# Filler matmuls on TensorE through the last attention steps and the attention tail

A Trainium2 kernel in raw Bass, reviewed for correctness before it was run.

## The reference

~~~python
import numpy as np
import jax
import jax.numpy as jnp
def _softmax(x, axis=-1):
    return jax.nn.softmax(x, axis=axis)
def _gelu(x):
    return jax.nn.gelu(x, approximate=True)
def _silu(x):
    return jax.nn.silu(x)
def _sigmoid(x):
    return jax.nn.sigmoid(x)
def _layernorm(x, axis=-1, eps=1e-05):
    m = jnp.mean(x, axis=axis, keepdims=True)
    v = jnp.var(x, axis=axis, keepdims=True)
    return (x - m) / jnp.sqrt(v + eps)
def _scatter_add(tgt, idx, src, axis=0):
    return tgt.at[idx].add(src)
def _segment_sum(src, seg, n):
    return jax.ops.segment_sum(src, seg, n)
kernel_name = 'mk_xattn_ffn_d1_seqx_r8_b7cc3f'
def setup_inputs(seed: int=0):
    np.random.seed(seed)
    _w = jnp.asarray
    def _rec_inputs():
        import jax
        import jax.numpy as jnp
        _rk = jax.random.key(seed)
        x = -0.0002928 + 1 * jax.random.normal(jax.random.fold_in(_rk, 1), (64, 64, 128), jnp.float32)
        _lenS = 64 - jax.random.randint(jax.random.fold_in(_rk, 7), (64,), 0, max(1, 64 // 4) + 1, jnp.int32)
        _lenS2 = 64 - jax.random.randint(jax.random.fold_in(_rk, 8), (64,), 0, max(1, 64 // 4) + 1, jnp.int32)
        _ctx_1024P = jax.random.normal(jax.random.fold_in(_rk, 11), (64, 16, 128), jnp.float32)
        _ctx_1024c = jax.random.dirichlet(jax.random.fold_in(_rk, 511), 0.3 * jnp.ones((16,), jnp.float32), (64, 64))
        _ctx_1024t = jnp.einsum('bsk,bkd->bsd', _ctx_1024c, _ctx_1024P)
        _ctx_1024t = _ctx_1024t * jax.lax.rsqrt(jnp.mean(jnp.square(_ctx_1024t)) + 1e-12) * 0.953939
        ctx_1024 = -1.39393e-06 + 0.999914 * (_ctx_1024t + 0.3 * jax.random.normal(jax.random.fold_in(_rk, 611), (64, 64, 128), jnp.float32))
        _validS = jnp.arange(64)[None, :] < _lenS[:, None]
        _validS2 = jnp.arange(64)[None, :] < _lenS2[:, None]
        _causal = jnp.tril(jnp.ones((64, 64), dtype=bool))
        mask_1x1xSxS2_ik0 = jnp.where(jnp.broadcast_to(_validS2[0:1, None, None, :], (1, 1, 64, 64)), 0, 1).astype(jnp.int32)
        return (x, ctx_1024, mask_1x1xSxS2_ik0)
    x, ctx_1024, mask_1x1xSxS2_ik0 = _rec_inputs()
    def _L0_xattn_setup():
        import jax, jax.numpy as jnp
        import numpy as np
        import math
        B, S, D, H = (2, 256, 128, 16)
        DK = D // H
        def _split_heads(x):
            b, s, _ = x.shape
            return x.reshape(b, s, H, DK).transpose(0, 2, 1, 3)
        key = jax.random.key(seed)
        ks = jax.random.split(key, 12)
        xavier = math.sqrt(6.0 / (D + D))
        inp = {'query': jax.random.normal(ks[0], (B, S, D), jnp.float32), 'key': jax.random.normal(ks[1], (B, S, D), jnp.float32), 'value': jax.random.normal(ks[2], (B, S, D), jnp.float32), 'mask': jnp.tril(jnp.ones((S, S), jnp.int32))[None, None], 'Wq': jax.random.uniform(ks[3], (D, D), jnp.float32, -xavier, xavier), 'bq': jnp.zeros((D,), jnp.float32), 'Wk': jax.random.uniform(ks[4], (D, D), jnp.float32, -xavier, xavier), 'bk': jnp.zeros((D,), jnp.float32), 'Wv': jax.random.uniform(ks[5], (D, D), jnp.float32, -xavier, xavier), 'bv': jnp.zeros((D,), jnp.float32), 'Wo': jax.random.uniform(ks[6], (D, D), jnp.float32, -xavier, xavier), 'bo': jnp.zeros((D,), jnp.float32)}
        return inp
    _L0_xattn_all = _L0_xattn_setup()
    _L0_xattn_in = {k: v for k, v in _L0_xattn_all.items() if k in ('Wq', 'bq', 'Wk', 'bk', 'Wv', 'bv', 'Wo', 'bo')}
    del _L0_xattn_all
    def _L0_ffn_setup():
        import jax, jax.numpy as jnp
        import numpy as np
        B, S, D, F, E = (4, 256, 128, 512, 8)
        LN_EPS = 1e-05
        key = jax.random.key(seed)
        ks = jax.random.split(key, 6)
        sc = 0.02
        return {'x': jax.random.normal(ks[0], (B, S, D), dtype=jnp.float32), 'Wr': jax.random.normal(ks[1], (D, E), dtype=jnp.float32) * sc, 'br': jnp.zeros((E,), jnp.float32), 'ln_g': jnp.ones((D,), jnp.float32), 'ln_b': jnp.zeros((D,), jnp.float32), 'W1': jax.random.normal(ks[2], (E, D, F), dtype=jnp.float32) * sc, 'b1': jnp.zeros((E, F), jnp.float32), 'W2': jax.random.normal(ks[3], (E, F, D), dtype=jnp.float32) * sc, 'b2': jnp.zeros((E, D), jnp.float32)}
    _L0_ffn_all = _L0_ffn_setup()
    _L0_ffn_in = {k: v for k, v in _L0_ffn_all.items() if k in ('Wr', 'br', 'ln_g', 'ln_b', 'W1', 'b1', 'W2', 'b2')}
    del _L0_ffn_all
    return {'x': x, 'ctx_1024': ctx_1024, 'mask_1x1xSxS2_ik0': mask_1x1xSxS2_ik0, 'L0_xattn_Wq': _L0_xattn_in['Wq'], 'L0_xattn_bq': _L0_xattn_in['bq'], 'L0_xattn_Wk': _L0_xattn_in['Wk'], 'L0_xattn_bk': _L0_xattn_in['bk'], 'L0_xattn_Wv': _L0_xattn_in['Wv'], 'L0_xattn_bv': _L0_xattn_in['bv'], 'L0_xattn_Wo': _L0_xattn_in['Wo'], 'L0_xattn_bo': _L0_xattn_in['bo'], 'L0_ffn_Wr': _L0_ffn_in['Wr'], 'L0_ffn_br': _L0_ffn_in['br'], 'L0_ffn_ln_g': _L0_ffn_in['ln_g'], 'L0_ffn_ln_b': _L0_ffn_in['ln_b'], 'L0_ffn_W1': _L0_ffn_in['W1'], 'L0_ffn_b1': _L0_ffn_in['b1'], 'L0_ffn_W2': _L0_ffn_in['W2'], 'L0_ffn_b2': _L0_ffn_in['b2']}
def reference(x, ctx_1024, mask_1x1xSxS2_ik0, L0_xattn_Wq, L0_xattn_bq, L0_xattn_Wk, L0_xattn_bk, L0_xattn_Wv, L0_xattn_bv, L0_xattn_Wo, L0_xattn_bo, L0_ffn_Wr, L0_ffn_br, L0_ffn_ln_g, L0_ffn_ln_b, L0_ffn_W1, L0_ffn_b1, L0_ffn_W2, L0_ffn_b2):
    import jax
    import jax.numpy as jnp
    def _L0_xattn_ref(query, key, value, mask, Wq, bq, Wk, bk, Wv, bv, Wo, bo):
        import jax, jax.numpy as jnp
        import numpy as np
        import math
        B, S, D, H = (2, 256, 128, 16)
        DK = D // H
        def _split_heads(x):
            b, s, _ = x.shape
            return x.reshape(b, s, H, DK).transpose(0, 2, 1, 3)
        q = _split_heads(query @ Wq.T + bq)
        k = _split_heads(key @ Wk.T + bk)
        v = _split_heads(value @ Wv.T + bv)
        scale = 1.0 / math.sqrt(DK)
        scores = jnp.einsum('bhqd,bhkd->bhqk', q, k) * scale
        scores = jnp.where(mask == 0, jnp.float32(-1000000000.0), scores)
        attn = jax.nn.softmax(scores, axis=-1)
        out = jnp.einsum('bhqk,bhkd->bhqd', attn, v)
        out = out.transpose(0, 2, 1, 3).reshape(query.shape[0], -1, D)
        return out @ Wo.T + bo
    def _L0_ffn_ref(x, Wr, br, ln_g, ln_b, W1, b1, W2, b2):
        import jax, jax.numpy as jnp
        import numpy as np
        B, S, D, F, E = (4, 256, 128, 512, 8)
        LN_EPS = 1e-05
        tokens_shape = x.shape[:-1]
        xt = x.reshape(-1, x.shape[-1])
        router_logits = xt @ Wr + br
        router_probs = jax.nn.softmax(router_logits, axis=-1)
        gates = jnp.max(router_probs, axis=-1, keepdims=True)
        idx = jnp.argmax(router_probs, axis=-1)
        onehot = jax.nn.one_hot(idx, E, dtype=xt.dtype)
        mu = jnp.mean(xt, axis=-1, keepdims=True)
        var = jnp.mean(jnp.square(xt - mu), axis=-1, keepdims=True)
        xn = (xt - mu) * jax.lax.rsqrt(var + LN_EPS) * ln_g + ln_b
        h = jnp.einsum('te,td,edf->tf', onehot, xn, W1) + b1[idx]
        h = jax.nn.relu(h)
        y = jnp.einsum('te,tf,efd->td', onehot, h, W2) + b2[idx]
        y = y * gates
        return y.reshape(tokens_shape + (y.shape[-1],))
    x = x + _L0_xattn_ref(_layernorm(x, axis=-1), ctx_1024, ctx_1024, mask_1x1xSxS2_ik0, L0_xattn_Wq, L0_xattn_bq, L0_xattn_Wk, L0_xattn_bk, L0_xattn_Wv, L0_xattn_bv, L0_xattn_Wo, L0_xattn_bo)
    x = x + _L0_ffn_ref(_layernorm(x, axis=-1), L0_ffn_Wr, L0_ffn_br, L0_ffn_ln_g, L0_ffn_ln_b, L0_ffn_W1, L0_ffn_b1, L0_ffn_W2, L0_ffn_b2)
    return x
_drawn_inputs = setup_inputs
def setup_inputs(seed=0):
    import zlib
    import numpy as np
    out = dict(_drawn_inputs(seed))
    spreads = {'L0_xattn_bq': (0.0, 0.29),
     'L0_xattn_bk': (0.0, 0.8),
     'L0_xattn_bv': (0.0, 0.1),
     'L0_xattn_bo': (0.0, 0.1),
     'L0_ffn_br': (0.0, 0.449),
     'L0_ffn_ln_g': (1.0, 0.6),
     'L0_ffn_ln_b': (0.0, 0.8),
     'L0_ffn_b1': (0.0, 0.8),
     'L0_ffn_b2': (0.0, 0.543)}
    factors = {'L0_ffn_Wr': 3.242, 'L0_ffn_W1': 5.657, 'L0_ffn_W2': 4.48}
    for name, (base, spread) in spreads.items():
        noise = np.random.default_rng([zlib.crc32(name.encode()), seed]).standard_normal(out[name].shape)
        drawn = base * np.exp(spread * noise) if base else spread * noise
        out[name] = jnp.asarray(drawn.astype(out[name].dtype))
    for name, factor in factors.items():
        out[name] = (out[name] * factor).astype(out[name].dtype)
    return out
~~~

## The kernel before

This version passed the check below.

Parts that the change does not touch are left out, as marked.

~~~python
from contextlib import ExitStack
import numpy as np
import concourse.bass as bass
from concourse import mybir
F32, BF16, I32 = mybir.dt.float32, mybir.dt.bfloat16, mybir.dt.int32
ALU = mybir.AluOpType
ACT = mybir.ActivationFunctionType
AX = mybir.AxisListType
NB, S, D, H = 64, 64, 128, 16
DK = D // H
E, F = 8, 512
T = NB * S
P = 128
NP = T // P
FC = F // P
SLOTS = (T + E * (P - 1)) // P
MORE = SLOTS - E
TE = T + P
DUMMY = T
EPS = 1e-5
MASKED = -1e9
RW = D + 4
OW = E + D
RT = OW + 5
WP = F + FC * D + FC + D
GP = 4
NG = NP // GP
UNITS = [(0, 3)] + [(GP * g + 3, GP) for g in range(NG - 2)] + [(NP - 5, 2), (NP - 3, 3)]
NU = len(UNITS)
UR = 4
FIRST = -10
def wait(eng, sem, value):
    if value > 0:
        eng.wait_ge(sem, value)
def group_ops(step):
    early = {("k", 0): -4, ("k", 1): 0, ("v", 0): None, ("v", 1): None, ("q", 0): 0}
    ops = [("q0", 0)] if step == -2 else []
    return ops + [(name, g) for name, lead in (("q", 2), ("k", 5), ("v", 4), ("xnT", 3)) for g in range(NG)
                  if step == early.get((name, g), GP * g - lead)]
def unit_steps(u):
    first, n = UNITS[u]
    last = first + n - 1
    at = dict(xb=last, onT=last + 2, o0=last + 3, o1=last + 4, scale=last + 5, pick=last + 6, ranks=last + 9)
    if u == 0:
        at.update(xb=last + 3, onT=last + 3, o0=last + 4)
    if u == NU - 4:
        at.update(pick=last + 5, ranks=last + 6)
    if u == NU - 3:
        at.update(o1=last + 3, scale=last + 4, pick=last + 4, ranks=last + 5)
    return at
def unit_at(step, name):
    return next((u for u in range(NU) if unit_steps(u)[name] == step), None)
def unit_of(p):
    return next(u for u, (first, n) in enumerate(UNITS) if first <= p < first + n)
def part(u, m):
    n = UNITS[u][1]
    half = 2 if n == GP or u == NU - 1 else n
    return range(0, half) if m == 0 else range(half, n)
def group_at(step, lead):
    g, rest = divmod(step + lead, GP)
    return g if rest == 0 and 0 <= g < NG else None
BANK = {("r", NU - 4): 7, ("o1", NU - 3): 7, ("onT", NU - 2): 7, ("o0", NU - 2): 7, ("onT", NU - 1): 7, ("o0", NU - 1): 7,
        ("r", NU - 2): 3, ("r", NU - 1): 3}
GROUP_BANK = {("k", 0): 3}
def bank_of(name, u):
    return BANK.get((name, u), 6)
def fill_order():
    bank = {3: [], 6: [], 7: []}
    for i in range(FIRST, NP):
        if 0 <= i - 2 < NP:
            bank[6].append(("pv", i - 2))
        if 0 <= i < 2:
            bank[6].append(("v", i))
        if 2 <= i < 5:
            bank[6].append(("weights", i - 2))
        for name, u in (("r", unit_at(i, "ranks")), ("o0", unit_at(i, "o0")), ("o1", unit_at(i, "o1")), ("onT", unit_at(i, "onT"))):
            if u is not None and (name != "o1" or len(part(u, 1))):
                bank[bank_of(name, u)].append((name, u))
        for key in group_ops(i):
            bank[GROUP_BANK.get(key, 7)].append(key)
    for key in (("pv", NP - 2), ("onT", NU - 1), ("pv", NP - 1), ("o0", NU - 1), ("onT1", NU - 1), ("r", NU - 2), ("o1", NU - 1),
                ("r", NU - 1)):
        bank[bank_of(*key)].append(key)
    return {key: n + 1 for b in bank for n, key in enumerate(bank[b])}
def build(nc, x, xT, ctxT, mask, wa, wb, wc, wpk, out):
    rows = nc.dram_tensor("rows_dram", [E * TE + P, RW], F32).ap()
    fills = fill_order()
    with ExitStack() as ctx:
        def sb(name, shape, dt=F32):
            return ctx.enter_context(nc.sbuf_tensor(name, shape, dt))
        def sem(name):
            return ctx.enter_context(nc.semaphore(name))
        Wa = sb("Wa", [P, D + 6])
        Wb = sb("Wb", [P, 2 * D])
        Wc = sb("Wc", [P, E + 2 * D + 2 * E + D + E])
        Wk, bk, bq, bv, bo, gcol, bcol = Wa[:, 0:D], *(Wa[:, D + n:D + n + 1] for n in range(6))
        Wq, Wv = Wb[:, 0:D], Wb[:, D:2 * D]
        Wox, Wo, Wr = Wc[:, 0:OW], Wc[:, OW:OW + D], Wc[:, OW + D:OW + D + E]
        bo_r, br_r = Wc[:, OW + D + E:2 * OW + D + E], Wc[:, 2 * OW + D + E:2 * OW + D + 2 * E]
        Wrc = sb("Wrc", [P, E])
        idle = sb("idle", [P, 512], BF16)
        bqs = sb("bqs", [P, 1])
        bo_e = sb("bo_e", [P, OW])
        ident = sb("ident", [P, P])
        eye2 = sb("eye2", [P, 2, S], BF16)
        before = sb("before", [P, P], BF16)
        ones = sb("ones", [P, P], BF16)
        avg = sb("avg", [P, P])
        hm16 = sb("hm16", [P, H])
        hmask = sb("hmask", [P, 4])
        upoff = sb("upoff", [P, E])
        desc = sb("desc", [P, E])
        maski = sb("maski", [P, S], I32)
        maskf = sb("maskf", [P, S])
        rowany = sb("rowany", [P, 1])
        pen = sb("pen", [P, 4, S], BF16)
        empty = sb("empty", [P, RW])
        half = sb("half", [P, 2])
        X = sb("X", [P, NP, D])
        XT = sb("XT", [P, T])
        C = sb("C", [P, T])
        st1 = sb("st1", [P, 4, 6])
        mv1 = sb("mv1", [P, 2, GP, 2])
        ve1 = sb("ve1", [P, 2, GP])
        rs1 = sb("rs1", [P, 2, GP])
        nm1 = sb("nm1", [P, 2, GP])
        xn = sb("xn", [P, 2, GP, D])
        xnT = sb("xnT", [P, GP * P])
        QT = sb("QT", [P, 2, GP * P])
        KT = sb("KT", [P, 2, GP * P])
        Kb = sb("Kb", [P, 3, 4, P])
        VB = sb("VB", [P, 3, 2 * GP, H // 2, 2, DK + 1])
        Pr = sb("Pr", [P, 2, H * S])
        mx = sb("mx", [P, 2, H])
        PT = sb("PT", [P, 2, H * S])
        rsum = sb("rsum", [P, 2, H])
        On = sb("On", [P, 8, D])
        OT = sb("OT", [P, GP * P])
        xb = sb("xb", [P, 2, GP, OW])
        row = sb("row", [P, UR, GP, RT])
        st2 = sb("st2", [P, GP, 6])
        mv2 = sb("mv2", [P, 2, GP, 2])
        ve2 = sb("ve2", [P, 2, GP, 2])
        lgm = sb("lgm", [P, 2, GP, E])
        lg = sb("lg", [P, 2, GP, E])
        lmx = sb("lmx", [P, 2, GP])
        lsub = sb("lsub", [P, 2, GP, E])
        lex = sb("lex", [P, 2, GP, E])
        lsum = sb("lsum", [P, 2, GP])
        cand = sb("cand", [P, 2, GP, E])
        cmx = sb("cmx", [P, 2, GP])
        oh = sb("oh", [P, 2, GP + 1, E], BF16)
        pt2 = sb("pt2", [P, 2, GP, E])
        posi = sb("posi", [P, UR, GP], I32)
        cnt = sb("cnt", [1, E])
        cnti = sb("cnti", [1, E], I32)
        ends = sb("ends", [1, E], I32)
        blki = sb("blki", [1, E], I32)
        blk = sb("blk", [1, 4, E])
        sl = sb("sl", [1, MORE, E])
        le = sb("le", [1, MORE, E])
        lc = sb("lc", [1, MORE, E])
        se = sb("se", [1, MORE])
        sc_ = sb("sc_", [1, MORE])
        siota = sb("siota", [1, MORE])
        sr = sb("sr", [1, MORE])
        sr2 = sb("sr2", [1, MORE])
        slotf = sb("slotf", [1, 2, MORE])
        slot = sb("slot", [1, 2, MORE], I32)
        R, NW, LA, NA = 10, 3, 2, 2
        xh = sb("xh", [P, 3, P])
        WA = sb("WA", [P, E, WP])
        WR = sb("WR", [P, NW, WP])
        G = sb("G", [P, R, RW])
        xg = sb("xg", [P, 2, P])
        hT = sb("hT", [P, 2, F])
        yb = sb("yb", [P, 2, D])
        ot = sb("ot", [P, R, D])
        ps = ctx.enter_context(nc.psum_tensor("ps", [P, 8, 512], F32))
        psS = ps[:, 0:4, 0:4 * S]
        psPV = ps[:, 6, 0:H * (DK + 1)]
        s_wa, s_wb, s_wc, s_mask = (sem(f"w_in_{n}") for n in "abcm")
        s_we = sem("w_in_experts")
        s_empty, s_last = sem("empty_row"), sem("last_block_emptied")
        s_end = sem("expert_ends")
        s_const, s_cdve, s_tab = sem("consts"), sem("dve_consts"), sem("table_steps")
        s_idle, s_vz, s_hm = sem("idle_operand"), sem("v_zeroed"), sem("head_mask")
        s_bqs, s_pen, s_wrc, s_bo = sem("bqs_ready"), sem("penalty_ready"), sem("router_weights"), sem("output_bias")
        x_in = [sem(f"x_in{g}") for g in range(NG)]
        t_in = [sem(f"xT_in{g}") for g in range(NG)]
        c_in = [sem(f"c_in{g}") for g in range(NG)]
        filled = {b: sem(f"bank{b}_filled") for b in (3, 4, 5, 6, 7)}
        freed = {b: sem(f"bank{b}_read") for b in (3, 4, 5, 6, 7)}
        s_st1, s_ag1, s_ve1, s_rs1, s_nm1, s_xn = (sem(n) for n in (
            "ln1_stats", "ln1_moments", "ln1_var_eps", "ln1_rstd", "ln1_shift", "xn"))
        s_kb, s_xb, s_s, s_mx, s_sub, s_p = (sem(n) for n in (
            "k_blocks", "x_plus_bo", "scores", "row_max", "softmax_shift", "probs"))
        s_rc, s_st2, s_ag2, s_ve2, s_rs2, s_nm2 = (sem(n) for n in (
            "row_sums", "ln2_stats", "ln2_moments", "ln2_var_eps", "ln2_rstd", "ln2_shift"))
        s_lgm, s_lg, s_lmx, s_lsub, s_cand, s_cmx, s_oh, s_seen, s_lex, s_ls, s_gate, s_pt2, s_pos, s_tok = (sem(n) for n in (
            "scaled_logits", "logits", "top_logit", "logits_shifted", "candidates", "first_candidate", "one_hot", "seen",
            "gate_exp", "gate_sum", "gate", "place_parts", "places", "token_ids"))
        r_out = [sem(f"row_out{u}") for u in range(UR)]
        s_tot, s_slot = sem("totals"), sem("slot_table")
        b_xh, b_w1, b_w2 = sem("b_normed"), sem("b_w1_staged"), sem("b_w2_staged")
        g_in = [sem(f"rows_in{u}") for u in range(R)]
        o_out = [sem(f"result_out{u}") for u in range(R)]
        p_out = [sem(f"padding_out{e}") for e in range(E)]
        b_tx, b_xg, b_up = sem("b_transposed"), sem("b_xT"), sem("b_up")
        b_ra, b_rd = sem("b_relu_act"), sem("b_relu_dve")
        b_dn, b_y, b_o = sem("b_down"), sem("b_y"), sem("b_result")
        block = ctx.enter_context(nc.Block())
        def nth(*key):
            return fills[key]
        def last_o(u):
            return "o1" if len(part(u, 1)) else "o0"
        def await_filled(eng, name, u):
            eng.wait_ge(filled[bank_of(name, u)], nth(name, u))
        def await_read(eng, name, u):
            eng.wait_ge(freed[bank_of(name, u)], nth(name, u))
        def groups_of(u):
            first, n = UNITS[u]
            return range(first // GP, (first + n - 1) // GP + 1)
        def o_ps(u, m):
            return ps[:, bank_of(f"o{m}", u), 0:3 * OW].rearrange("p (k c) -> p k c", c=OW)
        def r_ps(u):
            return ps[:, bank_of("r", u), 0:E * UNITS[u][1]]
        def rows_out(u):
            return 16 * sum(UNITS[w][1] for w in range(u % UR, u + 1, UR))
        def weights(s):
            return WA[:, s, :] if s < E else WR[:, s % NW, :]
        def w1_of(s, c):
# ... lines 233 to 292 left out
        def _(pool):
# ... lines 294 to 364 left out
            def head_blocks(p):
# ... lines 366 to 369 left out
                g.tensor_tensor(out=Kb[:, p % 3, :, :],
                                in0=KT[:, p // GP % 2, c:c + P][:, None, :].to_broadcast([P, 4, P]),
                                in1=hmask[:, :, None].to_broadcast([P, 4, P]), op=ALU.mult).then_inc(s_kb, 1)
            for i in range(FIRST, NP - 3):
                for gr in range(NG):
                    if i == GP * gr - (8 if gr < 2 else 6):
# ... lines 376 to 381 left out
                if (u := unit_at(i - 1, "scale")) is not None:
                    rstd2(u)
                    token_ids(u)
                if 0 <= i + 2 < NP:
                    head_blocks(i + 2)
                if (u := unit_at(i, "xb")) is not None:
                    base_rows(u)
                for u, (first, n) in enumerate(UNITS[:NU - 5]):
                    k = i - (first + n - 1 + 11)
                    if 0 <= k < n:
                        send(u, [k])
            head_blocks(NP - 1)
            send(NU - 5, [0, 1, 2, 3])
            send(NU - 4, [0])
# ... lines 396 to 417 left out
        def _(act):
# ... lines 419 to 447 left out
            def evict_q(gr, lo, hi):
# ... lines 449 to 451 left out
                a.activation(QT[:, gr % 2, lo:hi], ps[:, 7, lo:hi], ACT.Identity, bias=bqs[:, 0:1], scale=scale).then_inc(freed[7], 1)
            for i in range(FIRST, NP):
                if 0 <= i - 1 < NP:
                    copy_p(i - 1)
                if i == 0:
# ... lines 457 to 461 left out
                if (u := unit_at(i, "onT")) is not None:
                    copy_o(u, "onT", range(UNITS[u][1]))
                if 0 <= i < NP:
                    act.wait_ge(s_sub, i + 1)
                    wait(act, s_pen, 3 if i == 0 else 0)
# ... lines 467 to 491 left out
                if (u := unit_at(i, "pick")) is not None and u < NU - 2:
                    gate_exp(u)
            copy_p(NP - 1)
            copy_o(NU - 1, "onT", part(NU - 1, 0))
            gate_exp(NU - 2)
# ... lines 497 to 525 left out
        def _(dve):
# ... lines 527 to 634 left out
            def attn_consts():
# ... lines 636 to 642 left out
                v.tensor_scalar(pen[:], maskf[:, None, :].to_broadcast([P, 4, S]), -1.0, -MASKED, ALU.add, ALU.mult).then_inc(s_pen, 1)
            for i in range(FIRST, NP):
                if 0 <= i < NP:
                    dve.wait_ge(s_s, i + 1)
                    v.tensor_reduce(out=mx[:, i % 2, :], in_=psS.rearrange("p g (i k) -> p g i k", k=S), axis=AX.X,
                                    op=ALU.max).then_inc(s_mx, 1)
                if 0 <= i - 2 < NP:
                    normalise(i - 2)
                if 0 <= i < NP:
                    dve.wait_ge(s_mx, i + 1)
                    wait(dve, filled[5], i - 1)
# ... lines 654 to 716 left out
                for u in range(NU - 1):
                    if i == unit_steps(u)["o1" if len(part(u, 1)) else "o0"]:
                        var_eps2(u)
            normalise(NP - 2)
            scale_logits(NU - 2)
            pick(NU - 2)
            one_hot(NU - 2)
            normalise(NP - 1)
            gate(NU - 2)
            residual(NU - 1, 0)
# ... lines 727 to 748 left out
                dve.wait_ge(s_tab, base + k[0])
            dve.wait_ge(s_tot, 1)
            v.tensor_copy(ends[:], ps[0:1, 7, 0:E]).then_inc(s_end, 1)
            link(v.tensor_tensor(out=cnt[:], in0=ps[0:1, 7, 0:E], in1=upoff[0:1, :], op=ALU.add))
            link(v.tensor_copy(cnti[:], cnt[:]))
            link(v.tensor_scalar(blki[:], cnti[:], P.bit_length() - 1, None, ALU.arith_shift_right))
            link(v.tensor_scalar(blk[:, 0, :], blki[:], 1, -1, ALU.max, ALU.add))
            for n, d in enumerate((1, 2, 4)):
                link(v.tensor_copy(blk[:, n + 1, 0:d], blk[:, n, 0:d]))
                link(v.tensor_tensor(out=blk[:, n + 1, d:E], in0=blk[:, n, d:E], in1=blk[:, n, 0:E - d], op=ALU.add))
            cum = blk[:, 3:4, :].to_broadcast([1, MORE, E])
            link(v.tensor_tensor(out=le[:], in0=cum, in1=sl[:], op=ALU.is_le))
            link(v.tensor_reduce(out=se[:], in_=le[:], axis=AX.X, op=ALU.add))
            link(v.tensor_tensor(out=lc[:], in0=le[:], in1=cum, op=ALU.mult))
            link(v.tensor_reduce(out=sc_[:], in_=lc[:], axis=AX.X, op=ALU.max))
            link(v.tensor_tensor(out=sr[:], in0=siota[:], in1=sc_[:], op=ALU.subtract))
            link(v.tensor_scalar(sr2[:], sr[:], float(P), None, ALU.mult))
            link(v.scalar_tensor_tensor(out=sr[:], in0=se[:], scalar=float(TE), in1=sr2[:], op0=ALU.mult, op1=ALU.add))
            link(v.tensor_scalar(slotf[:, 1, :], sr[:], float(E * TE), None, ALU.min))
            link(v.tensor_scalar(slotf[:, 0, :], se[:], float(E - 1), None, ALU.min))
            v.tensor_copy(slot[:], slotf[:]).then_inc(s_slot, 1)
            dve.wait_ge(s_slot, 1)
            dve.wait_ge(s_we, 128)
            def expert_of(s):
                return dve.value_load(slot[0:1, 0, s - E:s - E + 1], min_val=0, max_val=E - 1)
            def stage_w2(s, ex):
                wait(dve, b_dn, s - NW + 1)
                wait(dve, b_ra, NA * (s - NW + 1))
                v.tensor_copy(WR[:, s % NW:s % NW + 1, F:WP], WA[:, bass.ds(ex, 1), F:WP]).then_inc(b_w2, 1)
            def norm(t):
                q = t % R
                dve.wait_ge(g_in[q], 16 * (t // R + 1))
                wait(dve, b_tx, t - 2)
                v.tensor_scalar(xh[:, t % 3, :], G[:, q, 0:D], G[:, q, D + 3:D + 4], G[:, q, D:D + 1],
                                ALU.mult, ALU.add).then_inc(b_xh, 1)
            norm(0)
            norm(1)
            norm(2)
            for s in range(SLOTS + 1):
                if s < SLOTS:
                    dve.wait_ge(b_up, s + 1)
                    wait(dve, b_dn, s - 1)
                    for c in range(NA, FC):
                        v.tensor_scalar(hT[:, s % 2, P * c:P * c + P], h_ps(s, c), b1_of(s, c), 0.0,
                                        ALU.add, ALU.max).then_inc(b_rd, 1)
                    if E <= s + 2 < SLOTS:
                        ex = expert_of(s + 2)
                    if s + 3 < SLOTS:
                        norm(s + 3)
                if s >= 1:
                    t = s - 1
                    q = t % R
                    wait(dve, o_out[q], 16 * (t // R))
                    dve.wait_ge(b_dn, t + 1)
                    v.tensor_tensor(out=yb[:, t % 2, :], in0=ps[:, 6 + t % 2, 0:D], in1=b2_of(t), op=ALU.add).then_inc(b_y, 1)
                    dve.wait_ge(b_y, t + 1)
                    v.scalar_tensor_tensor(out=ot[:, q, :], in0=yb[:, t % 2, :], scalar=G[:, q, D + 2:D + 3],
                                           in1=G[:, q, 0:D], op0=ALU.mult, op1=ALU.add).then_inc(b_o, 1)
                if E <= s + 2 < SLOTS:
                    stage_w2(s + 2, ex)
        @block.tensor
        def _(pe):
            mm = nc.tensor.matmul
            def spin(n):
                for _ in range(n):
                    mm(ps[:, 0, :], idle[:, 0:P], idle[:], start=True, stop=True, skip_group_check=True)
            def project_v(gr, bank):
                for b in range(2 * GP):
                    for h2 in range(2):
                        last = mm(ps[64 * h2:64 * h2 + 64, bank, 64 * b:64 * b + 64],
                                  C[:, GP * P * gr + 64 * b:GP * P * gr + 64 * b + 64],
                                  Wv.rearrange("p (j t d) -> p j t d", t=2, d=DK)[:, :, h2, :],
                                  start=True, stop=True, skip_group_check=True)
                last.then_inc(filled[bank], 1)
            def attend(p):
                pe.wait_ge(freed[4], p + 1)
                pe.wait_ge(freed[5], p + 1)
                pe.wait_ge(freed[6 if p < 2 * GP else 7], nth("v", p // GP))
                wait(pe, freed[6], nth("pv", p) - 1)
                for j in range(H // 2):
                    for b in range(2):
                        last = mm(psPV[64 * b:64 * b + 64, 18 * j:18 * j + 18],
                                  PT[:, p % 2, 128 * j + 64 * b:128 * j + 64 * b + 64],
                                  VB[:, p // GP % 3, 2 * (p % GP) + b, j, :, :].rearrange("p a b -> p (a b)"),
                                  start=True, stop=True, skip_group_check=True)
                last.then_inc(filled[6], 1)
            def transpose_p(p):
                pe.wait_ge(s_p, p + 1)
                for m in range(2):
                    wait(pe, freed[4 + m], p)
                    for j in range(4):
                        last = nc.tensor.transpose(ps[:, 4 + m, 128 * j:128 * j + 128],
                                                   Pr[:, p % 2, 128 * (4 * m + j):128 * (4 * m + j) + 128], ident[:])
                    last.then_inc(filled[4 + m], 1)
            def claim(name, u):
                wait(pe, freed[bank_of(name, u)], nth(name, u) - 1)
            def transpose_o(u, name, ks):
                claim(name, u)
                for k in ks:
                    p = UNITS[u][0] + k
                    pe.wait_ge(freed[6], nth("pv", p))
                    last = nc.tensor.transpose(ps[:, bank_of(name, u), P * (k - ks[0]):P * (k - ks[0]) + P], On[:, p % 8, :], ident[:])
                last.then_inc(filled[bank_of(name, u)], 1)
            def project_o(u, m):
                if not len(part(u, m)):
                    return
                first = UNITS[u][0]
                for gr in groups_of(u):
                    pe.wait_ge(t_in[gr], 16)
                await_read(pe, "onT1" if u == NU - 1 and m == 1 else "onT", u)
                claim(f"o{m}", u)
                for n, k in enumerate(part(u, m)):
                    o = o_ps(u, m)[:, n, :]
                    mm(o, OT[:, P * k:P * k + P], Wox, start=True, stop=False, skip_group_check=True)
                    last = mm(o[:, 0:E], XT[:, P * (first + k):P * (first + k + 1)], Wrc[:],
                              start=False, stop=True, skip_group_check=True)
                last.then_inc(filled[bank_of(f"o{m}", u)], 1)
            def rank(u):
                n = UNITS[u][1]
                wait(pe, s_const, 17 if u == 0 else 0)
                pe.wait_ge(s_oh, u + 1)
                wait(pe, s_seen, u)
                wait(pe, s_sub, NP if bank_of("r", u) == 3 else 0)
                claim("r", u)
                for k in range(n):
                    mm(r_ps(u)[:, E * k:E * n].rearrange("p (k e) -> p k e", e=E), ones[:],
                       oh[:, u % 2, k:k + 1, :].to_broadcast([P, n - k, E]), start=(k == 0), stop=False, skip_group_check=True)
                mm(r_ps(u), before[:], oh[:, u % 2, 1:n + 1, :].rearrange("p k e -> p (k e)"),
                   start=False, stop=True, skip_group_check=True).then_inc(filled[bank_of("r", u)], 1)
            pe.wait_ge(s_idle, 1)
            spin(14)
            for i in range(FIRST, NP):
                if 0 <= i < NP:
                    q, c = i // GP % 2, P * (i % GP)
                    pe.wait_ge(freed[7], nth("q" if i else "q0", i // GP))
                    pe.wait_ge(s_kb, i + 1)
                    wait(pe, s_sub, i)
                    wait(pe, s_pen, 3 if i == 0 else 0)
                    wait(pe, s_const, 9 if i == 0 else 0)
                    for j in (0, 2, 1, 3):
                        m = j // 2
                        mm(psS[:, j, :], eye2[64 * m:64 * m + 64].rearrange("p a b -> p (a b)"),
                           pen[64 * m:64 * m + 64].rearrange("p a b -> p (a b)"), start=True, stop=False, skip_group_check=True)
                    for j in range(4):
                        for b in range(2):
                            last = mm(psS[64 * b:64 * b + 64, j, :],
                                      QT[32 * j:32 * j + 32, q, c + 64 * b:c + 64 * b + 64],
                                      Kb[32 * j:32 * j + 32, i % 3, :, 64 * b:64 * b + 64],
                                      start=False, stop=True, skip_group_check=True)
                    last.then_inc(s_s, 1)
                if 0 <= i - 2 < NP:
                    attend(i - 2)
                if 0 <= i - 1 < NP:
                    transpose_p(i - 1)
                if 0 <= i < 2:
                    wait(pe, freed[6], nth("v", i) - 1)
                    project_v(i, 6)
                if i == 2:
                    pe.wait_ge(s_const, 11)
                    pe.wait_ge(s_wc, 16)
                    pe.wait_ge(freed[6], nth("weights", 0) - 1)
                    mm(ps[:, 6, 0:E], avg[:], Wr, start=True, stop=True).then_inc(filled[6], 1)
                if i == 3:
                    pe.wait_ge(freed[6], nth("weights", 1) - 1)
                    mm(ps[:, 6, 0:E], Wo, Wrc[:], start=True, stop=True).then_inc(filled[6], 1)
                if i == 4:
                    pe.wait_ge(freed[6], nth("weights", 2) - 1)
                    mm(ps[:, 6, 0:OW], bv.to_broadcast([P, P]), Wox, start=True, stop=False, skip_group_check=True)
                    mm(ps[:, 6, 0:E], bo.to_broadcast([P, P]), Wrc[:], start=False, stop=True, skip_group_check=True).then_inc(filled[6], 1)
                if (u := unit_at(i, "ranks")) is not None:
                    rank(u)
                if (u := unit_at(i, "o0")) is not None:
                    project_o(u, 0)
                if (u := unit_at(i, "o1")) is not None:
                    project_o(u, 1)
                if (u := unit_at(i, "onT")) is not None:
                    transpose_o(u, "onT", range(UNITS[u][1]))
                for name, gr in (op for op in group_ops(i) if op[0] in ("q0", "q")):
                    lo, hi = (0, P) if name == "q0" else (P if gr == 0 else 0, GP * P)
                    spin(3 if name == "q0" else 0)
                    wait(pe, s_wb, 16 if gr == 0 else 0)
                    wait(pe, freed[7], nth(name, gr) - 1)
                    mm(ps[:, 7, lo:hi], Wq, xnT[:, lo:hi], start=True, stop=True).then_inc(filled[7], 1)
                for gr in (g for name, g in group_ops(i) if name == "k"):
                    pe.wait_ge(c_in[gr], 16)
                    wait(pe, s_wa, 16 if gr == 0 else 0)
                    bank = GROUP_BANK.get(("k", gr), 7)
                    wait(pe, freed[bank], nth("k", gr) - 1)
                    mm(ps[:, bank, :], Wk, C[:, GP * P * gr:GP * P * (gr + 1)], start=True, stop=True).then_inc(filled[bank], 1)
                for gr in (g for name, g in group_ops(i) if name == "v"):
                    wait(pe, freed[7], nth("v", gr) - 1)
                    project_v(gr, 7)
                for gr in (g for name, g in group_ops(i) if name == "xnT"):
                    wait(pe, s_const, 5 if gr == 0 else 0)
                    spin(7 if gr == 0 else 0)
                    wait(pe, freed[7], nth("xnT", gr) - 1)
                    for k in range(GP):
                        pe.wait_ge(s_xn, GP * gr + k + 1)
                        last = nc.tensor.transpose(ps[:, 7, P * k:P * k + P], xn[:, gr % 2, k, :], ident[:])
                    last.then_inc(filled[7], 1)
            attend(NP - 2)
            transpose_p(NP - 1)
            transpose_o(NU - 1, "onT", part(NU - 1, 0))
            attend(NP - 1)
            project_o(NU - 1, 0)
            transpose_o(NU - 1, "onT1", part(NU - 1, 1))
            rank(NU - 2)
            project_o(NU - 1, 1)
            spin(12)
            rank(NU - 1)
            pe.wait_ge(s_seen, NU)
            await_read(pe, "o0", NU - 1)
            mm(ps[0:1, 7, 0:E], ones[:, 0:1], oh[:, NU % 2, 0, :], start=True, stop=True).then_inc(s_tot, 1)
            spin(30)
            pe.wait_ge(s_we, 128)
            for s in range(-1, SLOTS + 1):
                if s + 1 < SLOTS:
                    t = s + 1
                    pe.wait_ge(b_xh, t + 1)
                    wait(pe, b_xg, t - 1)
                    nc.tensor.transpose(ps[:, 4 + t % 2, 0:P], xh[:, t % 3, :], ident[:]).then_inc(b_tx, 1)
                if 0 <= s < SLOTS:
                    wait(pe, b_w1, s - E + 1)
                    pe.wait_ge(b_xg, s + 1)
                    wait(pe, b_ra, NA * (s - 1))
                    wait(pe, b_rd, (FC - NA) * (s - 1))
                    for c in range(FC):
                        last = mm(h_ps(s, c), w1_of(s, c), xg[:, s % 2, :], start=True, stop=True)
                    last.then_inc(b_up, 1)
                if s >= 1:
                    t = s - 1
                    wait(pe, b_y, t - 1)
                    wait(pe, b_w2, t - E + 1)
                    for c in range(FC):
                        if c < NA:
                            pe.wait_ge(b_ra, NA * t + c + 1)
                        else:
                            pe.wait_ge(b_rd, (FC - NA) * t + c - NA + 1)
                        last = mm(ps[:, 6 + t % 2, 0:D], hT[:, t % 2, P * c:P * c + P], w2_of(t, c),
                                  start=(c == 0), stop=(c == FC - 1))
                    last.then_inc(b_dn, 1)
_NAMES = ["x", "xT", "ctxT", "mask", "wa", "wb", "wc", "wpk"]
def kernel(**inputs):
    import concourse.bacc as bacc
    from concourse.bass_utils import run_bass_kernel_spmd
    a = {n: np.asarray(v) for n, v in inputs.items()}
    g = "L0_xattn_"
    f = "L0_ffn_"
    laid = {
        "x": a["x"].reshape(T, D), "xT": a["x"].reshape(T, D).T, "ctxT": a["ctx_1024"].reshape(T, D).T,
        "mask": np.tile(a["mask_1x1xSxS2_ik0"].reshape(S, S), (2, 1)),
        "wa": np.concatenate([a[g + "Wk"].T] + [v[:, None] for v in (
            a[g + "bk"], a[g + "bq"], a[g + "bv"], a[g + "bo"], a[f + "ln_g"], a[f + "ln_b"])], axis=1),
        "wb": np.concatenate([a[g + "Wq"].T, a[g + "Wv"].T], axis=1),
        "wc": np.concatenate([
            np.zeros((P, E), np.float32), a[g + "Wo"].T, a[g + "Wo"], a[f + "Wr"], np.zeros((P, E), np.float32),
            np.broadcast_to(a[g + "bo"], (P, D)), np.broadcast_to(a[f + "br"], (P, E))], axis=1),
        "wpk": np.concatenate([
            a[f + "W1"],
            a[f + "W2"].reshape(E, FC, P, D).transpose(0, 2, 1, 3).reshape(E, P, F),
            a[f + "b1"].reshape(E, FC, P).transpose(0, 2, 1),
            np.broadcast_to(a[f + "b2"][:, None, :], (E, P, D))], axis=2),
    }
    nc = bacc.Bacc("TRN2", target_bir_lowering=False, num_devices=1)
    arrays, aps = {}, []
    for n in _NAMES:
        arrays[f"in_{n}"] = np.ascontiguousarray(laid[n])
        aps.append(nc.dram_tensor(f"in_{n}", arrays[f"in_{n}"].shape, mybir.dt.from_np(arrays[f"in_{n}"].dtype),
                                  kind="ExternalInput").ap())
    out = nc.dram_tensor("out_0", (T, D), F32, kind="ExternalOutput").ap()
    build(nc, *aps, out)
    r = run_bass_kernel_spmd(nc, [arrays], core_ids=[0])
    return r.results[0]["out_0"].reshape(NB, S, D)
~~~

## The change

TensorE has idle gaps in the last five attention steps and in the tail that leads to the router totals, because it waits there on the softmax and copy chains of the other engines. The change issues short bursts of dummy matmuls with `spin` in those gaps: three at the end of each step from `LAST` to `NP - 2`, and two to seven between the tail operations. The array clock should then stay at its full rate into the expert phase. The dummy results are never read and the bursts touch no semaphore.

~~~diff
--- before.py
+++ after.py
@@ -28,8 +28,9 @@
 UNITS = [(0, 3)] + [(GP * g + 3, GP) for g in range(NG - 2)] + [(NP - 5, 2), (NP - 3, 3)]
 NU = len(UNITS)
 UR = 4
 FIRST = -10
+LAST = NP - 5
 def wait(eng, sem, value):
     if value > 0:
         eng.wait_ge(sem, value)
 def group_ops(step):
@@ -945,15 +946,21 @@
                     for k in range(GP):
                         pe.wait_ge(s_xn, GP * gr + k + 1)
                         last = nc.tensor.transpose(ps[:, 7, P * k:P * k + P], xn[:, gr % 2, k, :], ident[:])
                     last.then_inc(filled[7], 1)
+                spin(3 if LAST <= i < NP - 1 else 0)
+            spin(2)
             attend(NP - 2)
+            spin(7)
             transpose_p(NP - 1)
             transpose_o(NU - 1, "onT", part(NU - 1, 0))
+            spin(2)
             attend(NP - 1)
             project_o(NU - 1, 0)
+            spin(3)
             transpose_o(NU - 1, "onT1", part(NU - 1, 1))
             rank(NU - 2)
+            spin(2)
             project_o(NU - 1, 1)
             spin(12)
             rank(NU - 1)
             pe.wait_ge(s_seen, NU)
~~~

## The check

The check is the build for the chip, then a run in the instruction-level simulator with its race detector on. The run must end, and the outputs must be finite and agree with the reference within bounds. The ways it can end:

A. it passes
B. a data race: two accesses to the same memory (SBUF, PSUM or DRAM) that nothing orders, a PSUM bank conflict among them
C. a semaphore race: a wait that different increments can meet, or an increment or clear that is not ordered with a wait and can change what the wait sees
D. deadlock or hang: instructions wait on each other for ever, whether the build finds the cycle, the simulator stops, or the run times out
E. NaN or inf turns up in an output or on the way
F. wrong values: finite, but they differ from the reference by more than the check allows
G. a read of memory that was never written or still holds another tile's data, or an access out of bounds
H. the build refuses the kernel: no space, an operand or instruction that the hardware rules do not allow, or a check of the builder such as low-precision accumulation
I. the chip stops the program with an error

## The review, before the run

**What the change adds.** Each `spin` matmul is `mm(ps[:, 0, :], idle[:, 0:P], idle[:], start=True, stop=True, ...)`. It writes all 512 columns of PSUM bank 0 on 128 partitions, and it neither waits nor increments. Its safety rests entirely on what TensorE waited for earlier. The TensorE page of the Trainium skill supports the motive, since a PE idle for several microseconds drops to half clock.

**Bank 0 during attention.** `psS = ps[:, 0:4, 0:4 * S]` puts scores in banks 0 to 3, so bank 0 holds a quarter of every step's scores. TensorE writes them and increments `s_s`. VectorE reads them in the `tensor_reduce` into `mx`. It then runs `normalise(i - 2)`, waits on `s_mx`, and reads them again for the shift that raises `s_sub`. The shift is in an omitted part, but `act.wait_ge(s_sub, i + 1)` and the PE guard `wait(pe, s_sub, i)` before the next scores fix its role. Bank 0 is free after scores `i` only once `s_sub >= i + 1`.

**In-loop spins, steps 27 to 30 (NP = 32, LAST = 27).** The spin stands at the end of step `i`. By then TensorE has waited only for `s_sub >= i`, and for `s_p >= i` in `transpose_p(i - 1)`. Both concern the previous step.

Step 30 is the clearest case:
- TensorE issues scores 30, `attend(28)`, `transpose_p(29)` and `transpose_o(7, "onT", ...)`. No rank, `o0`, `o1` or group operation falls here.
- `transpose_o` waits for `freed[6]` at `nth("pv", 28)`, which is `normalise(28)`. VectorE runs that before shift 30.
- Its claim on bank 7 waits for the reader of `("o1", 6)`. That read feeds `var_eps2(6)` at step 29.
- Nothing therefore waits for shift 30, and three writes of bank 0 follow at once.

The release of `normalise(28)` lets both engines go: VectorE into the shift and TensorE into a few transposes and then the spin. The shift reads 1024 PSUM columns. By the VectorE page's 120 + FD cycles at 0.96 GHz, that is about 1.2 us. Three 512-column matmuls take about 0.65 us warm, so the accesses may overlap in time as well as lacking an order.

Step 27 has the same shape. The only later work is `rank(4)`, which waits for `normalise(25)` through its claim on bank 6, and for `s_oh`. The visible code gives no dependence on shift 27.

**Tail spins.** `spin(2)` after the loop and `spin(7)` after `attend(NP - 2)` come before `transpose_p(NP - 1)`, the first visible wait (`s_p >= 32`) that implies `s_sub >= 32`. They stand against the reads of scores 31. The later bursts of 2, 3 and 2 follow that wait, so bank 0 is dead by then.

**Existing spins, for contrast.** `spin(14)`, `spin(3)` and `spin(7)` come before scores 0. `spin(12)` and `spin(30)` come after `rank(NU - 2)`, which waits for `s_sub` at NP. Each original spin falls where bank 0 has no pending reader.

**Checked and found safe.**
- Counts: no increment or wait changes, so `fill_order` and all `filled`/`freed` numbers hold.
- Deadlock: a spin waits for nothing, and TensorE still reaches every later instruction.
- `idle` is written once before `s_idle`, and nothing shown writes it again.
- Shape: 512 fp32 columns fill exactly one bank, bf16 operands are legal, and `start=True` does not touch bank 3.
- The next scores stay behind `wait(pe, s_sub, i)`, and their penalty matmul opens with `start=True`, so stale spin data cannot accumulate.

**Consequence.** A TensorE write and a VectorE read of one bank and partition quadrant have no order between them. The PSUM page calls this a collision that the hardware does not arbitrate. Without a detector, a shift that reads bank 0 after the spin would take spin results as the first quarter of the scores and could give finite wrong values; the race detector should stop the run first.

**Least trusted place:** `spin(3 if LAST <= i < NP - 1 else 0)`, which has no wait for `s_sub` at `i + 1`.

Chances: A 5%, B 87%, C 1%, D 1%, E 1%, F 3%, G 1%, H 0.5%, I 0.5%.

Forecast: B

## The result

The version failed with a data race.

~~~text
PsumBankConflict: PSUM bank conflict (core 0): PE WRITE(ps) and the earlier DVE READ(ps) both use PSUM bank 0, partitions 0-31, and nothing orders them: the earlier instruction is DVE instruction #339 and engine PE is only synchronized with DVE instructions through #338. Two engines may not access one 2048-byte PSUM bank within the same 32-partition quadrant at the same time, reads included and whether or not their bytes overlap (here partitions 0-127 on DVE and 0-127 on PE): the bank is one single-ported RAM per partition and the hardware does not arbitrate. On trn2 the NEFF runs to completion and NRT reports TRAINIUM_NC_ERROR_TYPE_PSUM_COLLISION (NRT_EXEC_COMPLETED_WITH_ERR, code 1004), a colliding read can return corrupted data and a colliding Activation or DVE write is mostly dropped; measured for every pairing of a PE write, an Activation read or write and a DVE read or write in one block, clean across quadrants and across banks. Order the two with a semaphore wait, or put them on different banks. (neuron-cc's scheduler fences such pairs, in a pass concourse does not run; Tile serializes the accesses to each PSUM bank.)
Prior Instruction I-3203 : DVE TensorTensor wait:S[bank5_filled]>=26 out=[dt.float32@Pr_set+1024:[[2048, 128], [1, 1024]]] in=[dt.float32@ps_set:[[4096, 128], [512, 4], [1, 256]], dt.float32@mx_set+16:[[32, 128], [1, 16], [0, 64]]] op=AluOpType.subtract  update:S[softmax_shift]++1
Current Instruction I-6259 :  PE Matmult out=[dt.float32@ps_set:[[4096, 128], [1, 512]]] in=[dt.bfloat16@idle_set:[[512, 128], [1, 512]], dt.bfloat16@idle_set:[[512, 128], [1, 128]]] start_tensor_calc=True stop_tensor_calc=True tile_size=(128, 128) tile_position=(0, 0) 
~~~

## The repair

A later version passed the same check. Against the failing version:

~~~diff
--- before.py
+++ after.py
@@ -23,19 +23,19 @@
 OW = E + D
 RT = OW + 5
 WP = F + FC * D + FC + D
 GP = 4
 NG = NP // GP
 UNITS = [(0, 3)] + [(GP * g + 3, GP) for g in range(NG - 2)] + [(NP - 5, 2), (NP - 3, 3)]
 NU = len(UNITS)
 UR = 4
 FIRST = -10
-LAST = NP - 5
+IDLE = {NP - 6: 3, NP - 5: 3, NP - 4: 3, NP - 3: 3, NP - 2: 3, NP - 1: 8}
 def wait(eng, sem, value):
     if value > 0:
         eng.wait_ge(sem, value)
 def group_ops(step):
     early = {("k", 0): -4, ("k", 1): 0, ("v", 0): None, ("v", 1): None, ("q", 0): 0}
     ops = [("q0", 0)] if step == -2 else []
     return ops + [(name, g) for name, lead in (("q", 2), ("k", 5), ("v", 4), ("xnT", 3)) for g in range(NG)
                   if step == early.get((name, g), GP * g - lead)]
 def unit_steps(u):
@@ -804,21 +804,21 @@
                     v.tensor_tensor(out=yb[:, t % 2, :], in0=ps[:, 6 + t % 2, 0:D], in1=b2_of(t), op=ALU.add).then_inc(b_y, 1)
                     dve.wait_ge(b_y, t + 1)
                     v.scalar_tensor_tensor(out=ot[:, q, :], in0=yb[:, t % 2, :], scalar=G[:, q, D + 2:D + 3],
                                            in1=G[:, q, 0:D], op0=ALU.mult, op1=ALU.add).then_inc(b_o, 1)
                 if E <= s + 2 < SLOTS:
                     stage_w2(s + 2, ex)
         @block.tensor
         def _(pe):
             mm = nc.tensor.matmul
-            def spin(n):
+            def spin(n, bank=0):
                 for _ in range(n):
-                    mm(ps[:, 0, :], idle[:, 0:P], idle[:], start=True, stop=True, skip_group_check=True)
+                    mm(ps[:, bank, :], idle[:, 0:P], idle[:], start=True, stop=True, skip_group_check=True)
             def project_v(gr, bank):
                 for b in range(2 * GP):
                     for h2 in range(2):
                         last = mm(ps[64 * h2:64 * h2 + 64, bank, 64 * b:64 * b + 64],
                                   C[:, GP * P * gr + 64 * b:GP * P * gr + 64 * b + 64],
                                   Wv.rearrange("p (j t d) -> p j t d", t=2, d=DK)[:, :, h2, :],
                                   start=True, stop=True, skip_group_check=True)
                 last.then_inc(filled[bank], 1)
             def attend(p):
@@ -828,18 +828,20 @@
                 wait(pe, freed[6], nth("pv", p) - 1)
                 for j in range(H // 2):
                     for b in range(2):
                         last = mm(psPV[64 * b:64 * b + 64, 18 * j:18 * j + 18],
                                   PT[:, p % 2, 128 * j + 64 * b:128 * j + 64 * b + 64],
                                   VB[:, p // GP % 3, 2 * (p % GP) + b, j, :, :].rearrange("p a b -> p (a b)"),
                                   start=True, stop=True, skip_group_check=True)
                 last.then_inc(filled[6], 1)
             def transpose_p(p):
+                wait(pe, freed[4], p)
+                spin(IDLE.get(p, 0), 4)
                 pe.wait_ge(s_p, p + 1)
                 for m in range(2):
                     wait(pe, freed[4 + m], p)
                     for j in range(4):
                         last = nc.tensor.transpose(ps[:, 4 + m, 128 * j:128 * j + 128],
                                                    Pr[:, p % 2, 128 * (4 * m + j):128 * (4 * m + j) + 128], ident[:])
                     last.then_inc(filled[4 + m], 1)
             def claim(name, u):
                 wait(pe, freed[bank_of(name, u)], nth(name, u) - 1)
@@ -941,25 +943,22 @@
                     project_v(gr, 7)
                 for gr in (g for name, g in group_ops(i) if name == "xnT"):
                     wait(pe, s_const, 5 if gr == 0 else 0)
                     spin(7 if gr == 0 else 0)
                     wait(pe, freed[7], nth("xnT", gr) - 1)
                     for k in range(GP):
                         pe.wait_ge(s_xn, GP * gr + k + 1)
                         last = nc.tensor.transpose(ps[:, 7, P * k:P * k + P], xn[:, gr % 2, k, :], ident[:])
                     last.then_inc(filled[7], 1)
-                spin(3 if LAST <= i < NP - 1 else 0)
-            spin(2)
             attend(NP - 2)
-            spin(7)
             transpose_p(NP - 1)
             transpose_o(NU - 1, "onT", part(NU - 1, 0))
-            spin(2)
+            spin(3)
             attend(NP - 1)
             project_o(NU - 1, 0)
             spin(3)
             transpose_o(NU - 1, "onT1", part(NU - 1, 1))
             rank(NU - 2)
             spin(2)
             project_o(NU - 1, 1)
             spin(12)
             rank(NU - 1)
~~~

## Which parts matter

Each of these was run through the same check:

- only the part of the repair at lines 813 to 815 (from `def spin(n):`) of the failing version: failed with a data race, as before
- only the part of the repair at lines 950 to 956 (from `spin(3 if LAST <= i < NP - 1 else 0)`) of the failing version: passed the check

## Why

**The conflict.** Each dummy matmul in `spin` writes all of PSUM bank 0: `mm(ps[:, 0, :], idle[:, 0:P], idle[:], ...)`. Bank 0 also holds a quarter of the current scores, because `psS = ps[:, 0:4, 0:4 * S]`. The added line `spin(3 if LAST <= i < NP - 1 else 0)` ends a step in which TensorE has just written those scores. Nothing in `spin` waits for their readers.

**Which trip.** T is 64 * 64 = 4096, so NP is 32 and `LAST` is 27. The tool's earlier instruction is a DVE subtract over four banks of `ps` that updates `softmax_shift`. It carries `wait:S[bank5_filled]>=26`. The code has `wait(dve, filled[5], i - 1)`, so i is 27. The offset `mx_set+16` agrees, since `i % 2` is then 1. The failing write therefore meets the softmax shift of step 27, the first step that got a burst.

**What TensorE had waited for.** In step 27 it issues scores 27 after `wait(pe, s_sub, i)`, which covers the shift of step 26. Then come `attend(25)`, `transpose_p(26)` and `rank(4)`. The claim of `rank(4)` on bank 6 waits for the reader of `("pv", 25)`, which is `normalise(25)`. VectorE runs `normalise(i - 2)` before the shift of the same step. This fits the message, in which PE is synchronized through DVE #338 and the shift is #339. The body of `normalise` is left out, so that #338 belongs to it is an inference. The wait that would cover the shift, `s_sub >= 28`, comes only before scores 28, after the burst.

**The repair.** Two parts were run:
- The new `bank=0` parameter of `spin` alone fails as before. With the default it writes the same bank.
- The edit from `spin(3 if LAST <= i < NP - 1 else 0)` onward passes alone. It deletes the in-loop bursts, the `spin(2)` after the loop and the `spin(7)`, and turns the later `spin(2)` into `spin(3)`.

The deletion is a real cure: the writes that could meet a pending read of bank 0 are gone. The added bursts that stay on bank 0 follow `transpose_p(NP - 1)`, which waits for `s_p >= 32`. ScalarE passes `act.wait_ge(s_sub, i + 1)` at its last step with the value 32 before it produces those probabilities, so the scores have been read. The line that raises `s_p` is left out, but the passing run supports this.

The rest of the repair brings the filler back elsewhere. `IDLE` and the lines in `transpose_p` put the bursts in bank 4 after `wait(pe, freed[4], p)`, just before TensorE overwrites that bank with its own transposes. For these steps that wait is already implied, because `attend(p - 1)` comes earlier in TensorE's order and waits for `freed[4]` at p. The version with all parts passes. The `IDLE` part alone was not run, and curing the race did not need it.

**Not settled.** The tool stops at the first conflict, so no run shows which of the other deleted bursts would race. By the visible lines step 30 also lacks a wait for its shift (not run). The `spin(7)` follows `attend(30)`, whose wait on bank 6 covers the read of `("r", 6)`. If VectorE makes that read after shift 31, this burst was already ordered. The reader is on left-out lines. Keeping the bursts on bank 0 behind a wait for `s_sub >= i + 1` should also order them (not run).

## On a chip

Yes, whenever the two accesses overlap in time, and also when the dummy write lands before the shift has read bank 0: the shift then takes spin results as scores. The PSUM page of the Trainium skill says that a TensorE write meeting a VectorE read in one bank and quadrant is not arbitrated, ends the run with status 1004 and mostly gives the reader wrong data, here softmax inputs. That they overlap in this kernel rests only on the review's timing estimate, and no run on a chip is shown.

## The review in hindsight

The review was right in letter, bank, engines and line. The deciding step was to compare the waits reached with the one needed: "By then TensorE has waited only for `s_sub >= i`". It named step 30 as the clearest case. The tool stopped earlier, at step 27, which the review also covered through the claim of `rank(4)` and `normalise(25)`.

One step went further than the visible code allows. On `spin(2)` and `spin(7)` it says "They stand against the reads of scores 31." It looked only for a wait on `s_p` or `s_sub`. In `fill_order`, bank 6 gets `("pv", 29)`, then `("r", 6)`, then `("pv", 30)`, so `attend(30)` waits for the read of the ranks of unit 6. That read may come after shift 31 on VectorE and would then order the `spin(7)`. The count was available, but the reader's place is on left-out lines, so the claim stays open. It does not affect the forecast.

## What to carry to other kernels

A dummy instruction whose result nobody reads still uses its output bank. When filler matmuls on all 128 rows are added at a new place, list every access to that bank by another engine, find the wait, earlier in TensorE's own order, that covers the last one before the filler, and check that the next one is ordered after the filler and reads no result that TensorE wrote there before it. A guard placed before the next real use of the bank does not cover filler issued ahead of it. Here a burst at the end of step 27 raced with that step's own softmax shift, while the version that put them in a bank TensorE had already waited for and was about to overwrite passed.
